# A change to a kernel

A Trainium2 kernel in Tile. Each change is traced through the code before it is run; then its result is given, and at the end why.

## The inputs

From the reference program:

~~~python
kernel_name = 'mk_adj_resnorm_d2_adj_256_fabafa'
def setup_inputs(seed: int = 0):
    np.random.seed(seed)
    _w = jnp.asarray
    def _rec_inputs():
        import jax
        import jax.numpy as jnp
        _gk = jax.random.key(seed)
        x = -0.0002928 + 1 * jax.random.normal(jax.random.fold_in(_gk, 1), (16, 1024, 256), jnp.float32)
        _a = jax.random.bernoulli(jax.random.fold_in(_gk, 2), 0.03125, (1024, 1024))
        _a = jnp.logical_or(_a, jnp.swapaxes(_a, -1, -2))
        _a = jnp.logical_or(_a, jnp.eye(1024, dtype=bool))
        _af = _a.astype(jnp.float32)
        _af = _af * jax.random.uniform(jax.random.fold_in(_gk, 3), (1024, 1024), jnp.float32, 0.05, 5.06092)
        adj = _af
        return x, adj
    x, adj = _rec_inputs()
    def _L0_gnn_setup():
        import jax, jax.numpy as jnp
        import numpy as np
        HEADS = 4
        key = jax.random.key(seed)
        k1, k2, k3 = jax.random.split(key, 3)
        B, N, C = (16, 1024, 256)
        x = jax.random.normal(k1, (B, N, C), dtype=jnp.float32)
        para = jnp.ones((1, C, 32, 32), dtype=jnp.float32)
        adj = jax.random.normal(k2, (N, N), dtype=jnp.float32)
        kv_w = jax.random.normal(k3, (C, 2 * C), dtype=jnp.float32) * 0.02
        return {'x': x, 'para': para, 'adj': adj, 'kv_w': kv_w}
    _L0_gnn_all = _L0_gnn_setup()
    _L0_gnn_in = {k: v for k, v in _L0_gnn_all.items() if k in ('para', 'kv_w', )}
    del _L0_gnn_all
    def _L1_gnn_setup():
        import jax, jax.numpy as jnp
        import numpy as np
        EPS = 1e-05
        def _batchnorm(x, gamma, beta):
            mu = jnp.mean(x, axis=0)
            var = jnp.var(x, axis=0)
            return (x - mu) * jax.lax.rsqrt(var + EPS) * gamma + beta
        key = jax.random.key(seed)
        ks = jax.random.split(key, 4)
        b, n, d, h, o = (32, 2048, 256, 512, 256)
        features = jax.random.normal(ks[0], (b, n, d), dtype=jnp.float32)
        A = jax.random.uniform(ks[1], (n, n), dtype=jnp.float32)
        lim1 = float(np.sqrt(6.0 / (d + h)))
        W1 = jax.random.uniform(ks[2], (h, d), minval=-lim1, maxval=lim1, dtype=jnp.float32)
        b1 = jnp.zeros((h,), jnp.float32)
        lim2 = float(np.sqrt(6.0 / (h + o)))
        W2 = jax.random.uniform(ks[3], (o, h), minval=-lim2, maxval=lim2, dtype=jnp.float32)
        b2 = jnp.zeros((o,), jnp.float32)
        g1 = jnp.ones((h,), jnp.float32)
        be1 = jnp.zeros((h,), jnp.float32)
        g2 = jnp.ones((o,), jnp.float32)
        be2 = jnp.zeros((o,), jnp.float32)
        return {'features': features, 'A': A, 'W1': W1, 'b1': b1, 'g1': g1, 'be1': be1, 'W2': W2, 'b2': b2, 'g2': g2, 'be2': be2}
    _L1_gnn_all = _L1_gnn_setup()
    _L1_gnn_in = {k: v for k, v in _L1_gnn_all.items() if k in ('W1', 'b1', 'g1', 'be1', 'W2', 'b2', 'g2', 'be2', )}
    del _L1_gnn_all
    return {
        "x": x,
        "adj": adj,
        "L0_gnn_para": _L0_gnn_in["para"],
        "L0_gnn_kv_w": _L0_gnn_in["kv_w"],
        "L1_gnn_W1": _L1_gnn_in["W1"],
        "L1_gnn_b1": _L1_gnn_in["b1"],
        "L1_gnn_g1": _L1_gnn_in["g1"],
        "L1_gnn_be1": _L1_gnn_in["be1"],
        "L1_gnn_W2": _L1_gnn_in["W2"],
        "L1_gnn_b2": _L1_gnn_in["b2"],
        "L1_gnn_g2": _L1_gnn_in["g2"],
        "L1_gnn_be2": _L1_gnn_in["be2"],
    }
~~~

## The kernel

This version passes the check below. Parts that the changes do not touch are left out, as marked.

~~~python
from contextlib import ExitStack
import numpy as np
import concourse.bass as bass
import concourse.tile as tile
from concourse import mybir
from concourse.masks import make_identity
from concourse._compat import with_exitstack
F32 = mybir.dt.float32
I32 = mybir.dt.int32
AF = mybir.ActivationFunctionType
ALU = mybir.AluOpType
AX = mybir.AxisListType
PSUM = bass.MemoryType.PSUM
DRAM = bass.MemoryType.DRAM
P = 128
HALF = 512
EPS = 1e-5
# ... lines 18 to 35 left out
):
    nc = tc.nc
    B, N, C = x.shape
    H = 4
    D = C // H
    NCH = N // P
    CC = C // P
    FH = W1.shape[0]
    HC = FH // P
    scale = float((1.0 + 1e-06) / (np.sqrt(D) + 1e-06))
    const = ctx.enter_context(tc.tile_pool(name="g_const", bufs=1))
    small = ctx.enter_context(tc.tile_pool(name="g_small", bufs=4))
    dram = ctx.enter_context(tc.tile_pool(name="g_scratch", bufs=1, space=DRAM))
    ps_s = ctx.enter_context(tc.tile_pool(name="g_ps_s", bufs=2, space=PSUM))
    ps_t = ctx.enter_context(tc.tile_pool(name="g_ps_t", bufs=2, space=PSUM))
    ps_o = ctx.enter_context(tc.tile_pool(name="g_ps_o", bufs=2, space=PSUM))
    def tile_s(name):
        return ps_s.tile([P, N], F32, tag="s", name=name)
    def tile_t(name):
        return ps_t.tile([P, HALF], F32, tag="t", name=name)
    def tile_o(name):
        return ps_o.tile([P, D], F32, tag="o", name=name)
    x1_d = [dram.tile([P, NCH, C], F32, tag=f"x1_{b}", name=f"x1_{b}") for b in range(B)]
# ... lines 59 to 67 left out
    def rsqrt(dst, src, eps):
        n = dst.shape[1]
        if eps:
            nc.gpsimd.tensor_scalar(dst, src, eps, None, ALU.add)
            src = dst
        nc.gpsimd.tensor_tensor(dst, src, mhalf[:, :n], ALU.pow)
    def layernorm(t, name):
        st = small.tile([P, NCH, 6], F32, tag="ln_st", name=f"st_{name}")
        mv = small.tile([P, NCH, 2], F32, tag="ln_mv", name=f"mv_{name}")
        rstd = small.tile([P, NCH], F32, tag="ln_rs", name=f"rs_{name}")
        for n in range(NCH):
            nc.vector.bn_stats(st[:, n, :], t[:, n, :])
            nc.vector.bn_aggr(mv[:, n, :], st[:, n, :])
        rsqrt(rstd, mv[:, :, 1], EPS)
        for n in range(NCH):
            nc.vector.tensor_scalar(
                t[:, n, :], t[:, n, :], mv[:, n, 0:1], rstd[:, n : n + 1], ALU.subtract, ALU.mult
            )
# ... lines 86 to 98 left out
    with (
        tc.tile_pool(name="g_l0c", bufs=1) as l0c,
        tc.tile_pool(name="g_xp", bufs=3) as xp,
        tc.tile_pool(name="g_xTp", bufs=2) as xTp,
        tc.tile_pool(name="g_crp", bufs=1) as crp,
        tc.tile_pool(name="g_wgp", bufs=NCH) as wgp,
        tc.tile_pool(name="g_qkv", bufs=2) as qkv,
        tc.tile_pool(name="g_pp", bufs=3) as pp,
        tc.tile_pool(name="g_ptp", bufs=3) as ptp,
    ):
        para_s = l0c.tile([P, CC, N], F32, name="para_s")
        kvw_s = l0c.tile([P, CC, 2 * C], F32, name="kvw_s")
        st = {}
# ... lines 112 to 120 left out
        def prologue(b):
            s = st[b]
            xt = s["x"]
            steps = []
            def step(f, *a):
                steps.append((f, a))
            def begin():
                s["xT"] = xTp.tile([P, CC, N], F32, tag="xT", name=f"xT_{b}")
                csum = small.tile([P, NCH], F32, tag="csum", name=f"csum_{b}")
                nc.vector.tensor_reduce(csum, xt, AX.X, ALU.add)
                s["ncol"] = small.tile([P, NCH], F32, tag="ncol", name=f"ncol_{b}")
                nc.vector.tensor_scalar(s["ncol"], csum, -1.0 / C, None, ALU.mult)
# ... lines 133 to 138 left out
                nc.vector.tensor_copy(s["xT"][:, c, half * HALF : (half + 1) * HALF], pt)
# ... lines 140 to 150 left out
                w = wgp.tile([P, N], F32, tag="wg", name=f"wg_{b}_{n}")
# ... lines 152 to 157 left out
            def graph_mm(c, part):
                if part == 0:
                    s["pg"] = tile_s(f"pg_{b}_{c}")
                    if c == 0:
                        s["qT"] = qkv.tile([P, CC, N], F32, tag="qT", name=f"qT_{b}")
                ps = s["pg"]
                for n in range(4 * part, 4 * part + 4):
                    for half in range(2):
                        hs = slice(half * HALF, (half + 1) * HALF)
                        nc.tensor.matmul(
                            ps[:, hs], xt[:, n, c * P : (c + 1) * P], s["wg", n][:, hs],
                            start=(n == 0), stop=(n == NCH - 1),
                        )
                if part == 1:
                    q = s["qT"][:, c, :]
                    nc.vector.scalar_tensor_tensor(
                        q, ps, -scale, para_s[:, c, :], op0=ALU.mult, op1=ALU.mult
                    )
                    nc.scalar.activation(q, q, AF.Relu)
# ... lines 177 to 254 left out
        def outputs(i):
# ... lines 256 to 265 left out
            if h == H - 1 and n == NCH - 1:
                layernorm(s["x"], f"l0_{b}")
                nc.gpsimd.dma_start(x1_d[b], s["x"])
                del st[b]
# ... lines 270 to 274 left out
        for i in range(len(units)):
# ... lines 276 to 284 left out
            if pending:
                f, a = pending.pop(0)
# ... lines 287 to 293 left out
    def transpose_weights(src, dst, rows, colsn, pool):
        t = pool.tile([P, rows // P, colsn], F32, name=f"wl_{rows}")
        nc.sync.dma_start(t, src.rearrange("(r p) c -> p r c", p=P))
        for c in range(colsn // P):
            pt = tile_t(f"pw_{rows}_{c}")
# ... lines 299 to 303 left out
    with (
        tc.tile_pool(name="g_wl", bufs=1) as wl,
        tc.tile_pool(name="g_ah", bufs=1) as ah,
        tc.tile_pool(name="g_x1p", bufs=3) as x1p,
        tc.tile_pool(name="g_aggp", bufs=2) as aggp,
        tc.tile_pool(name="g_hp", bufs=2) as hp,
    ):
# ... lines 311 to 318 left out
        for n in range(NCH):
            blk = adj_s[:, n, n * P : (n + 1) * P]
            nc.vector.tensor_add(blk, blk, ident)
            nc.vector.scalar_tensor_tensor(
                scr, blk, 1.0, ident, op0=ALU.mult, op1=ALU.mult, accum_out=diag[:, n : n + 1]
# ... lines 324 to 334 left out
        rsqrt(dinv, deg, 0.0)
        for n in range(NCH):
            nc.vector.tensor_scalar(adj_s[:, n, :], adj_s[:, n, :], dinv[:, n : n + 1], None, ALU.mult)
        for m in range(NCH):
            for half in range(2):
                pt = tile_t(f"pah_{m}_{half}")
# ... lines 341 to 344 left out
                nc.vector.tensor_scalar(
                    ahT[:, m, half * HALF : (half + 1) * HALF], pt, dinv[:, m : m + 1], None, ALU.mult
                )
        agg = {}
        def aggregate(b):
            xt = x1p.tile([P, NCH, C], F32, tag="x1", name=f"x1l_{b}")
            nc.sync.dma_start(xt, x1_d[b])
            t = aggp.tile([P, CC, N], F32, tag="agg", name=f"agg_{b}")
            for c in range(CC):
                ps = tile_s(f"pagg_{b}_{c}")
                for m in range(NCH):
                    for half in range(2):
                        hs = slice(half * HALF, (half + 1) * HALF)
                        nc.tensor.matmul(
                            ps[:, hs], xt[:, m, c * P : (c + 1) * P], ahT[:, m, hs],
# ... lines 360 to 363 left out
        def linear1(b):
            t = agg.pop(b)
            ht = hp.tile([P, HC, N], F32, tag="h", name=f"hw_{b}")
            for k in range(HC):
                ps = tile_s(f"ph_{b}_{k}")
                for c in range(CC):
                    for half in range(2):
                        hs = slice(half * HALF, (half + 1) * HALF)
# ... lines 372 to 375 left out
                nc.scalar.activation(ht[:, k, :], ps, AF.Identity, bias=cols["b1"][:, k : k + 1])
                for half in range(2):
                    nc.vector.bn_stats(
                        bn1_st[:, k, 2 * b + half, :], ht[:, k, half * HALF : (half + 1) * HALF]
# ... lines 380 to 387 left out
    def batchnorm_coeffs(stats, gamma, k, name):
        mv = const.tile([P, k, 2], F32, name=f"{name}_mv")
        sg = const.tile([P, k], F32, name=f"{name}_sg")
        for j in range(k):
            nc.vector.bn_aggr(mv[:, j, :], stats[:, j].rearrange("p a s -> p (a s)"))
        rsqrt(sg, mv[:, :, 1], EPS)
        nc.vector.tensor_mul(sg, sg, gamma)
        return mv, sg
    with tc.tile_pool(name="g_o2p", bufs=1) as o2p:
# ... lines 397 to 399 left out
        with tc.tile_pool(name="g_hl", bufs=3) as hl:
            mv1, sg1 = batchnorm_coeffs(bn1_st, cols["g1"], HC, "bn1")
            for b in range(B):
                ht = hl.tile([P, HC, N], F32, tag="hl", name=f"hl_{b}")
                nc.sync.dma_start(ht, h_d[b])
                for k in range(HC):
                    nc.vector.tensor_scalar(
                        ht[:, k, :], ht[:, k, :], mv1[:, k, 0:1], sg1[:, k : k + 1],
                        ALU.subtract, ALU.mult,
                    )
                    nc.scalar.activation(
                        ht[:, k, :], ht[:, k, :], AF.Relu, bias=cols["be1"][:, k : k + 1]
                    )
                for c in range(CC):
                    ps = tile_s(f"po2_{b}_{c}")
                    for k in range(HC):
                        for half in range(2):
                            hs = slice(half * HALF, (half + 1) * HALF)
# ... lines 418 to 421 left out
                    nc.scalar.activation(
                        o2T[b][:, c, :], ps, AF.Identity, bias=cols["b2"][:, c : c + 1]
                    )
                    for half in range(2):
                        nc.vector.bn_stats(
                            bn2_st[:, c, 2 * b + half, :],
                            o2T[b][:, c, half * HALF : (half + 1) * HALF],
                        )
        with tc.tile_pool(name="g_fin", bufs=4) as fin:
            mv2, sg2 = batchnorm_coeffs(bn2_st, cols["g2"], CC, "bn2")
            for b in range(B):
                xt = fin.tile([P, NCH, C], F32, tag="xf", name=f"xf_{b}")
                nc.sync.dma_start(xt, x1_d[b])
                for c in range(CC):
                    o = o2T[b][:, c, :]
                    nc.vector.tensor_scalar(
                        o, o, mv2[:, c, 0:1], sg2[:, c : c + 1], ALU.subtract, ALU.mult
                    )
                    nc.scalar.activation(o, o, AF.Identity, bias=cols["be2"][:, c : c + 1])
                for pair in range(NCH // 2):
                    pt = tile_t(f"pf_{b}_{pair}")
                    for j in range(2):
                        n = 2 * pair + j
# ... lines 445 to 449 left out
                    xs = xt[:, 2 * pair : 2 * pair + 2, :].rearrange("p n c -> p (n c)")
                    nc.vector.tensor_add(xs, pt, xs)
                layernorm(xt, f"l1_{b}")
                nc.gpsimd.dma_start(out[b].rearrange("(n p) c -> p n c", p=P), xt)
# ... lines 454 to 471 left out
):
    nc = tc.nc
    B, N, C = x.shape
    H = 4
    D = C // H
    NCH = N // P
    CC = C // P
    FH = W1.shape[0]
    HC = FH // P
    scale = float((1.0 + 1e-06) / (np.sqrt(D) + 1e-06))
    const = ctx.enter_context(tc.tile_pool(name="const", bufs=1))
    small = ctx.enter_context(tc.tile_pool(name="small", bufs=4))
    dram = ctx.enter_context(tc.tile_pool(name="scratch", bufs=1, space=DRAM))
# ... lines 485 to 491 left out
    def tile_s(name):
        return psum["s"].tile([P, N], F32, tag="s", name=name)
    def tile_t(name):
        return psum["t"].tile([P, HALF], F32, tag="t", name=name)
    def tile_o(name):
        return psum["o"].tile([P, HALF], F32, tag="o", name=name)
    x1_d = [dram.tile([P, NCH, C], F32, tag=f"x1_{b}", name=f"x1_{b}") for b in range(B)]
    c_d = [dram.tile([1, N], F32, tag=f"c_{b}", name=f"c_{b}") for b in range(B)]
    dinv_d = dram.tile([1, N], F32, tag="dinv", name="dinv")
    den_d = [dram.tile([H, HALF], F32, tag=f"den_{g}", name=f"den_{g}") for g in range(2 * B)]
# ... lines 502 to 510 left out
    def rsqrt(dst, src, eps):
        n = dst.shape[1]
        if eps:
            nc.gpsimd.tensor_scalar(dst, src, eps, None, ALU.add)
            src = dst
        nc.gpsimd.tensor_tensor(dst, src, mhalf[:, :n], ALU.pow)
    def layernorm(t, name):
        st = small.tile([P, NCH, 6], F32, tag="ln_st", name=f"st_{name}")
        mv = small.tile([P, NCH, 2], F32, tag="ln_mv", name=f"mv_{name}")
        rstd = small.tile([P, NCH], F32, tag="ln_rs", name=f"rs_{name}")
        for n in range(NCH):
            nc.vector.bn_stats(st[:, n, :], t[:, n, :])
            nc.vector.bn_aggr(mv[:, n, :], st[:, n, :])
        rsqrt(rstd, mv[:, :, 1], EPS)
        for n in range(NCH):
# ... lines 526 to 531 stand in the diff
            if b is None:
                nc.vector.tensor_add(dst, ps, src)
            else:
                nc.vector.scalar_tensor_tensor(dst, ps, b, src, op0=ALU.add, op1=ALU.add)
        up, low = bias or (None, None)
        def p1():
            t["a"] = bank(f"a_{name}")
            mm(1, t["a"], True)
            t["p1"] = temps("p1", name)
            nc.scalar.copy(t["p1"], t["a"])
# ... lines 542 to 546 left out
        def p2():
            mm(2, t["a"], False)
            if up is None:
                nc.scalar.copy(out[0], t["a"])
            else:
                nc.scalar.activation(out[0], t["a"], AF.Identity, bias=up)
# ... lines 553 to 577 left out
    H0, H1 = slice(0, HALF), slice(HALF, N)
    C0, C1 = slice(0, P), slice(P, C)
    M0, M1 = slice(0, NCH // 2), slice(NCH // 2, NCH)
# ... lines 581 to 589 left out
    xp = ctx.enter_context(tc.tile_pool(name="xp", bufs=3))
    graph = ExitStack()
    crp = graph.enter_context(tc.tile_pool(name="crp", bufs=1))
    wgp = graph.enter_context(tc.tile_pool(name="wgp", bufs=NCH))
    adjp = graph.enter_context(tc.tile_pool(name="adjp", bufs=1))
    xTp = graph.enter_context(tc.tile_pool(name="xTp", bufs=1))
    r_all = const.tile([P, B * H, 4, 2], F32, name="r_all")
    with (
        tc.tile_pool(name="l0c", bufs=1) as l0c,
        tc.tile_pool(name="qkv", bufs=2) as qkv,
# ... lines 600 to 606 stand in the diff
        kvw_s = l0c.tile([P, CC, 2 * C], F32, name="kvw_s")
        st = {}
        def load_x(b):
            t = xp.tile([P, NCH, C], F32, tag="x", name=f"x_{b}")
            src = x[b].rearrange("(n p) c -> p n c", p=P)
            if b == 0:
                for n in range(0, NCH, 4):
                    nc.sync.dma_start(t[:, n : n + 4, :], src[:, n : n + 4, :])
            else:
                nc.sync.dma_start(t, src)
            st[b] = {"x": t}
# ... lines 618 to 626 left out
        def prologue(b):
            s = st[b]
            xt = s["x"]
            first, steps, side = [], [], []
            def step(f, *a):
                steps.append((f, a))
            def begin():
                csum = small.tile([P, NCH], F32, tag="csum", name=f"csum_{b}")
                nc.vector.tensor_reduce(csum, xt, AX.X, ALU.add)
                s["ccol"] = small.tile([P, NCH], F32, tag="ccol", name=f"ccol_{b}")
                nc.vector.tensor_scalar(s["ccol"], csum, 1.0 / C, None, ALU.mult)
                if b == 0:
                    return
                ncol = small.tile([P, NCH], F32, tag="ncol", name=f"ncol_{b}")
                nc.vector.tensor_scalar(ncol, csum, -1.0 / C, None, ALU.mult)
                nc.sync.dma_start(c_d[b].rearrange("o (n p) -> p (o n)", p=P), ncol)
# ... lines 643 to 650 stand in the diff
                for j in range(4):
# ... lines 652 to 658 stand in the diff
                    hs = slice(half * HALF, (half + 1) * HALF)
                    for c in range(CC):
                        nc.tensor.matmul(
                            s["crow"][:, hs], ncmat, s["xT"][:, c, hs],
                            start=(c == 0), stop=(c == CC - 1),
                        )
            def weights_abs(n):
                w = wgp.tile([P, N], F32, tag="wg", name=f"wg_{b}_{n}")
                nc.scalar.activation(w, s["crow"], AF.Abs, bias=s["ccol"][:, n : n + 1])
                s["wg", n] = w
            def weights_tanh(n):
                w = s["wg", n]
                nc.scalar.activation(w, w, AF.Tanh, scale=0.5)
            def weights_adj(n):
                w = s["wg", n]
# ... lines 674 to 693 stand in the diff
                    q, ps, -scale, para_s[:, c, hs], op0=ALU.mult, op1=ALU.mult
                )
                nc.scalar.activation(q, q, AF.Relu)
            def graph_first(n):
                if n == 0:
                    both = tile_s("pg_0_0")
                    s["pg"] = [both[:, H0], both[:, H1], tile_o("pg_0_1_0"), tile_o("pg_0_1_1")]
                    s["qT"] = qkv.tile([P, CC, N], F32, tag="qT", name="qT_0")
                for c in range(CC):
                    for half, hs in enumerate((H0, H1)):
                        nc.tensor.matmul(
                            s["pg"][2 * c + half], xt[:, n, c * P : (c + 1) * P], s["wg", n][:, hs],
                            start=(n == 0), stop=(n == NCH - 1),
                        )
                if n == NCH - 1:
                    for c in range(CC):
                        for half, hs in enumerate((H0, H1)):
                            queries(c, hs, s["pg"][2 * c + half])
            def keys(kc, half):
                if kc == 0 and half == 0:
                    s["kT"] = qkv.tile([P, CC, N], F32, tag="kT", name=f"kT_{b}")
                ps = tile_t(f"pk_{b}_{kc}_{half}")
                hs = slice(half * HALF, (half + 1) * HALF)
                for c in range(CC):
                    nc.tensor.matmul(
                        ps, kvw_s[:, c, kc * P : (kc + 1) * P], s["xT"][:, c, hs],
                        start=(c == 0), stop=(c == CC - 1),
                    )
                nc.scalar.copy(s["kT"][:, kc, hs], ps)
            def values(pair):
                if pair == 0:
                    s["v"] = qkv.tile([P, NCH, C], F32, tag="v", name=f"v_{b}")
                pt = tile_t(f"pv_{b}_{pair}")
                for j in range(2):
                    n = 2 * pair + j
                    for c in range(CC):
                        nc.tensor.matmul(
# ... lines 731 to 751 stand in the diff
                side.append((weights_abs, (n,)))
                side.append((weights_tanh, (n,)))
                if n:
                    side.append((weights_adj, (n - 1,)))
            side.append((weights_adj, (NCH - 1,)))
            return first, steps, side
        PAIRS = H // 2
        units = [
            (b, pr, qh, m) for b in range(B) for pr in range(PAIRS) for qh in range(2)
# ... lines 761 to 765 left out
        def scores(i):
            b, pr, qh, m = units[i]
            qT, kT = st[b]["qT"], st[b]["kT"]
            ps = tile_s(f"ps_{i}")
            for kh in range(2):
                for hd in range(2):
                    r = slice(hd * D, (hd + 1) * D)
                    ks = slice(m * P + kh * D, m * P + (kh + 1) * D)
                    nc.tensor.matmul(
                        ps[kh * D : (kh + 1) * D, hd * HALF : (hd + 1) * HALF], kT[r, pr, ks],
                        qT[r, pr, qh * HALF : (qh + 1) * HALF], start=True, stop=True,
# ... lines 777 to 780 left out
        def outputs(i):
            b, pr, qh, m = units[i]
            s, p = st[b], A.pop(i)
            if m == 0:
                G[b, pr, qh] = {
                    "po": [tile_o(f"po_{i}_{kh}") for kh in range(2)],
                    "acc": accp.tile([P, N], F32, tag="acc", name=f"acc_{i}"),
                }
            g = G[b, pr, qh]
            for hd in range(2):
                h = 2 * pr + hd
                for kh in range(2):
                    r = slice(kh * D, (kh + 1) * D)
                    nc.tensor.matmul(
                        g["po"][kh][hd * D : (hd + 1) * D, :], s["v"][r, m, h * D : (h + 1) * D],
                        p[r, hd * HALF : (hd + 1) * HALF], start=(m == 0), stop=(m == NCH - 1),
# ... lines 797 to 799 left out
            elif m == 1:
                nc.vector.tensor_add(g["acc"], g.pop("p0"), p)
            else:
                nc.vector.tensor_add(g["acc"], g["acc"], p)
            if m == NCH - 1:
                k = (b * PAIRS + pr) * 2 + qh
                g["oT"] = op.tile([P, HALF], F32, tag="oT", name=f"oT_{k}")
                nc.scalar.copy(g["oT"], g["po"][0])
                nc.vector.tensor_add(g["oT"], g["po"][1], g["oT"])
        def normalise(b, pr):
            k = b * PAIRS + pr
            den = tile_t(f"den_{k}")
            for i in range(4):
                nc.tensor.matmul(
                    den[i * 32 : (i + 1) * 32, :], ones[:, :32],
                    G[b, pr, i // 2]["acc"][:, (i % 2) * HALF : (i % 2 + 1) * HALF],
                    start=True, stop=True,
                )
            row = rdp.tile([P, HALF], F32, tag="drow", name=f"drow_{k}")
            nc.scalar.copy(row, den)
            for i in range(4):
                nc.sync.dma_start(den_d[k][i : i + 1, :], row[i * 32 : i * 32 + 1, :])
            for qh in range(2):
                col = small.tile([P, 4, 2], F32, tag="dcol", name=f"dcol_{k}_{qh}")
# ... lines 824 to 828 left out
                G[b, pr, qh]["col"] = col
        def residual(b, pr, qh):
            g, s = G.pop((b, pr, qh)), st[b]
            k = (b * PAIRS + pr) * 2 + qh
            nc.vector.reciprocal(r_all[:, k], g["col"])
            pt = tile_t(f"poT_{k}")
            for j in range(4):
                nc.tensor.transpose(
                    pt[:, j * P : (j + 1) * P], g["oT"][:, j * P : (j + 1) * P], ident
                )
            o = rdp.tile([P, 4, 2, D], F32, tag="o", name=f"o_{k}")
            nc.vector.tensor_mul(
                o, pt.rearrange("p (n h d) -> p n h d", h=2, d=D),
                r_all[:, k].unsqueeze(3).to_broadcast([P, 4, 2, D]),
# ... lines 843 to 852 stand in the diff
            del fs[:k]
        aht = {}
        wl = {}
        dg = const.tile([P, 7, NCH], F32, name="dg")
        rows, diag, colh, deg, dinv = dg[:, 0], dg[:, 1], dg[:, 2:4], dg[:, 4], dg[:, 5]
        scr = const.tile([P, P], F32, name="scr")
        def load_weights():
            t = xTp.tile([P, CC, N], F32, tag="xT", name="wl")
            wl["w1"] = t[:, 0, :].rearrange("p (r c) -> p r c", c=C)
# ... lines 862 to 864 left out
        def transpose_weights():
# ... lines 866 to 868 left out
            for c in range(CC):
                pt = tile_t(f"pw1_{c}")
# ... lines 871 to 875 left out
            for pair in range(HC // 2):
                pt = tile_t(f"pw2_{pair}")
                for j in range(2):
                    k = 2 * pair + j
# ... lines 880 to 884 left out
                nc.vector.tensor_copy(
                    wl["w2T"][:, 2 * pair : 2 * pair + 2, :].rearrange("p k c -> p (k c)"), pt
                )
        def adjacency_diagonal():
            for n in range(NCH):
                nc.vector.scalar_tensor_tensor(
                    scr, adj_s[:, n, n * P : (n + 1) * P], 1.0, ident,
                    op0=ALU.mult, op1=ALU.mult, accum_out=diag[:, n : n + 1],
                )
        def adjacency_rows(n):
            nc.vector.tensor_reduce(rows[:, n : n + 1], adj_s[:, n, :], AX.X, ALU.add)
        def transpose_adjacency(m, half):
            if half == 0:
                aht[m] = wgp.tile([P, N], F32, tag="wg", name=f"ahT_{m}")
            pt = tile_t(f"pah_{m}_{half}")
# ... lines 900 to 903 left out
            nc.scalar.activation(
                aht[m][:, half * HALF : (half + 1) * HALF], pt, AF.Identity,
                accum_out=colh[:, half, m : m + 1],
            )
        def degrees():
# ... lines 909 to 912 left out
            rsqrt(dinv, deg, 0.0)
# ... lines 914 to 920 left out
        def scale_adjacency(m):
            nc.vector.scalar_tensor_tensor(
                aht[m], aht[m], dinv[:, m : m + 1], aht["row"], op0=ALU.mult, op1=ALU.mult
            )
        def adjacency_sums(i):
            if i == 0:
                aht["T"] = adjp.tile([P, 4, NCH // 2, HALF], F32, tag="adj", name="aT")
            lo, hi = aht[i], aht[i + NCH // 2]
            right_sums(
                nc.vector, [aht["T"][:, q, i, :] for q in range(4)],
                lo[:, H0], lo[:, H1], hi[:, H0], hi[:, H1],
            )
        x1l = {}
        def load_x1l(b):
            x1l[b] = xp.tile([P, NCH, C], F32, tag="x", name=f"x1l_{b}")
            nc.sync.dma_start(x1l[b], x1_d[b])
        agg = {}
        def aggregate_first(m):
            if m == 0:
                agg[0] = xTp.tile([P, CC, N], F32, tag="xT", name="agg_0")
                agg["ps"] = [tile_s(f"pagg_{c}") for c in range(CC)]
            for c in range(CC):
                for hs in (H0, H1):
                    nc.tensor.matmul(
                        agg["ps"][c][:, hs], x1l[0][:, m, c * P : (c + 1) * P], aht[m][:, hs],
                        start=(m == 0), stop=(m == NCH - 1),
                    )
            if m == NCH - 1:
                for c in range(CC):
                    nc.scalar.copy(agg[0][:, c, :], agg["ps"][c])
# ... lines 951 to 958 stand in the diff
            next_first, next_steps, next_side = prologue(1)
# ... lines 960 to 966 stand in the diff
                if n:
# ... lines 968 to 984 stand in the diff
                6: [(transpose_adjacency, (m, h)) for m in (4, 5) for h in (0, 1)],
                8: [(transpose_adjacency, (m, h)) for m in (6, 7) for h in (0, 1)],
                5: [(load_x1l, (0,))],
                7: [(load_x1l, (1,))],
                9: [(degrees, ())],
                10: [(transpose_weights, ())],
                12: [(add_identity, ())],
# ... lines 992 to 1001 stand in the diff
                for i in bursts[j]:
                    scores(i)
                if u == 0:
                    steps, side = next_steps, next_side
# ... lines 1006 to 1045 stand in the diff
        mv = const.tile([P, k, 2], F32, name=f"{name}_mv")
        sg = const.tile([P, k], F32, name=f"{name}_sg")
        sh = const.tile([P, k], F32, name=f"{name}_sh")
        def coefficients(j):
            g, s = sg[:, j : j + 1], sh[:, j : j + 1]
            nc.vector.bn_aggr(mv[:, j, :], stats[:, j].rearrange("p a s -> p (a s)"))
            rsqrt(g, mv[:, j, 1:2], EPS)
            nc.gpsimd.tensor_tensor(g, g, gamma[:, j : j + 1], ALU.mult)
            nc.gpsimd.tensor_tensor(s, mv[:, j, 0:1], g, ALU.mult)
            nc.gpsimd.tensor_tensor(s, beta[:, j : j + 1], s, ALU.subtract)
        return coefficients, sg, sh
    with (
        tc.tile_pool(name="ps8", bufs=8, space=PSUM) as ps8,
        tc.tile_pool(name="strt", bufs=1) as strt,
        tc.tile_pool(name="strs", bufs=2) as strs,
        tc.tile_pool(name="aggp", bufs=1) as aggp,
        tc.tile_pool(name="hp", bufs=2) as hp,
# ... lines 1063 to 1065 left out
    ):
        def bank(name):
            return ps8.tile([P, HALF], F32, tag="bank", name=name)
        def temps(k):
            return lambda key, name: strt.tile([P, HALF], F32, tag=f"{key}{k}", name=f"{key}_{name}")
        bn1_st = strt.tile([P, HC, 2 * B, 6], F32, name="bn1_st")
        wS = strt.tile([P, 4, C], F32, name="wS")
        F0, F1 = slice(0, C), slice(C, FH)
# ... lines 1074 to 1078 left out
        def x1_sums(b):
            x1S[b] = strs.tile([P, 4, NCH // 2, P], F32, tag="x1S", name=f"x1S_{b}")
            xt = x1l[b]
            left_sums(
                nc.gpsimd, [x1S[b][:, i] for i in range(4)],
                xt[:, M0, C0], xt[:, M1, C0], xt[:, M0, C1], xt[:, M1, C1],
            )
        def aggregate(b):
            pool, tag = (aggp, "agg") if b % 2 else (xTp, "xT")
            t = agg[b] = pool.tile([P, CC, N], F32, tag=tag, name=f"agg_{b}")
            xt, S, aT = x1l[b], x1S[b], aht["T"]
            def mm(k, ps, start):
                for i in range(NCH // 2):
                    lo, hi = aht[i], aht[i + NCH // 2]
                    left, right = {
                        1: (xt[:, i, C0], lo[:, H0]),
                        2: (xt[:, i + NCH // 2, C0], hi[:, H0]),
                        3: (S[:, 3, i, :], hi[:, H1]),
                        4: (xt[:, i + NCH // 2, C1], aT[:, 3, i, :]),
# ... lines 1098 to 1105 left out
            out = (t[:, 0, H0], t[:, 0, H1], t[:, 1, H0], t[:, 1, H1])
            return products(f"agg{b}", bank, out, mm, temps("a"), None)
        def linear1(b):
            t = agg.pop(b)
            ht = hp.tile([P, HC, N], F32, tag="h", name=f"hw_{b}")
            tT = strs.tile([P, 4, HALF], F32, tag="tT", name=f"tT_{b}")
            right_sums(
                nc.vector, [tT[:, i, :] for i in range(4)],
                t[:, 0, H0], t[:, 0, H1], t[:, 1, H0], t[:, 1, H1],
            )
            steps = []
            for g in range(2):
                up, low = g, 2 + g
                def mm(k, ps, start, g=g):
                    f0 = slice(g * P, (g + 1) * P)
                    f1 = slice(C + g * P, C + (g + 1) * P)
                    left, right = {
                        1: (w1T[:, 0, f0], t[:, 0, H0]),
                        2: (w1T[:, 1, f0], t[:, 1, H0]),
                        3: (wS[:, 3, f0], t[:, 1, H1]),
# ... lines 1126 to 1131 left out
                places = ((up, H0, 0), (up, H1, 1), (low, H0, 0), (low, H1, 1))
                out = [ht[:, k, hs] for k, hs, _ in places]
                bias = (cols["b1"][:, up : up + 1], cols["b1"][:, low : low + 1])
                steps += products(f"h{b}_{g}", bank, out, mm, temps("h"), bias)
                def stats(places=places, out=out):
                    for (k, _, half), o in zip(places, out):
                        nc.vector.bn_stats(bn1_st[:, k, 2 * b + half, :], o)
                steps.append(stats)
            steps.append(lambda: nc.gpsimd.dma_start(h_d[b], ht))
            return steps
# ... lines 1142 to 1155 left out
        def run_linear(steps, k):
            while steps and k:
                name = steps[0].__name__
                steps.pop(0)()
                k -= name.startswith("p")
            while steps and not steps[0].__name__.startswith("p"):
                steps.pop(0)()
        x1_sums(1)
        lin = linear1(0)
        for b in range(1, B):
# ... lines 1166 to 1174 left out
            steps = aggregate(b)
            for i, step in enumerate(steps):
                step()
                if i == len(steps) - 1 and b < B - 1:
# ... lines 1179 to 1186 left out
        def scale_shift1(h, k):
            nc.scalar.activation(
                h, h, AF.Relu, bias=sh1[:, k : k + 1], scale=sg1[:, k : k + 1]
            )
        t = agg.pop(B - 1)
        ht = hp.tile([P, HC, N], F32, tag="h", name=f"hw_{B - 1}")
        for k in range(HC):
            ps = [bank(f"ph_{k}_{half}") for half in range(2)]
            for c in range(CC):
                for half, hs in enumerate((H0, H1)):
# ... lines 1197 to 1202 left out
            for half, hs in enumerate((H0, H1)):
                nc.scalar.activation(
                    ht[:, k, hs], ps[half], AF.Identity, bias=cols["b1"][:, k : k + 1]
                )
                nc.vector.bn_stats(bn1_st[:, k, 2 * (B - 1) + half, :], ht[:, k, hs])
# ... lines 1208 to 1213 left out
    with tc.tile_pool(name="o2p", bufs=1) as o2p:
# ... lines 1215 to 1219 left out
        def load_x1(b, pool, tag):
            xf[b] = pool.tile([P, NCH, C], F32, tag=tag, name=f"xf_{b}")
            nc.sync.dma_start(xf[b], x1_d[b])
        coefficients2, sg2, sh2 = batchnorm(bn2_st, cols["g2"], cols["be2"], CC, "bn2")
        with (
            tc.tile_pool(name="hl", bufs=2) as hl,
# ... lines 1226 to 1228 left out
        ):
# ... lines 1230 to 1235 left out
            for b in range(B):
# ... lines 1237 to 1241 left out
                h = hs_of.pop(b)
                for c in range(CC):
                    ps = tile_s(f"po2_{b}_{c}")
                    for k in range(HC):
                        for hs in (H0, H1):
# ... lines 1247 to 1250 left out
                    if b == B - 1 and c == CC - 1:
                        for hs in (H0, H1):
                            nc.scalar.activation(
                                o2T[b][:, c, hs], ps[:, hs], AF.Identity,
                                bias=cols["b2"][:, c : c + 1],
# ... lines 1256 to 1260 left out
                    for half, hs in enumerate((H0, H1)):
                        nc.vector.bn_stats(bn2_st[:, c, 2 * b + half, :], o2T[b][:, c, hs])
# ... lines 1263 to 1267 left out
        with (
            tc.tile_pool(name="fin2", bufs=4) as fin2,
            tc.tile_pool(name="ps_held", bufs=3, space=PSUM) as ps_held,
            tc.tile_pool(name="ps_sum", bufs=2, space=PSUM) as ps_sum,
# ... lines 1272 to 1274 left out
        ):
            for b in range(3, 7):
                load_x1(b, fin2, "xf")
            def scale_shift(b):
                for hs in (H0, H1) if b == 0 else (slice(0, N),):
                    for c in range(CC):
                        o = o2T[b][:, c, hs]
                        nc.scalar.activation(
                            o, o, AF.Identity, bias=sh2[:, c : c + 1], scale=sg2[:, c : c + 1]
                        )
            held = {}
            def add_x1(b, pair):
                if b not in held:
                    held[b] = ps_held.tile([P, N], F32, tag="held", name=f"held_{b}")
                nc.tensor.matmul(
                    held[b][:, (pair - 2) * HALF : (pair - 1) * HALF], ident,
                    xf[b][:, 2 * pair : 2 * pair + 2, :].rearrange("p n c -> p (n c)"),
                    start=True, stop=False, skip_group_check=True,
                )
            def residual2(b):
                xt = xf[b]
                st = small.tile([P, NCH, 6], F32, tag="ln_st", name=f"st_l1_{b}")
                for pair in range(2):
                    pt = ps_sum.tile([P, HALF], F32, tag="sum", name=f"pf_{b}_{pair}")
                    for j in range(2):
                        n = 2 * pair + j
# ... lines 1301 to 1325 left out
                rstd, nmr, dif, var = (w[:, k, :] for k in range(4))
# ... lines 1327 to 1338 left out
            def finish(b, rstd, nmr):
                xt, hx = xf.pop(b), held.pop(b)
# ... lines 1341 to 1365 left out
def kernel_body(tc: tile.TileContext, *args):
    with tc.tile_pool(name="flag", bufs=1, space=DRAM) as flag:
# ... lines 1368 to 1377 left out
def kernel(**inputs):
# ... lines 1379 to 1385 left out
    for name in _INS:
        a = _np.ascontiguousarray(inputs[name])
        arrays[f"in_{name}_dram"] = a
        args.append(nc.dram_tensor(f"in_{name}_dram", a.shape, _mybir.dt.from_np(a.dtype), kind="ExternalInput").ap())
    for i, (shape, dtype) in enumerate(_OUTS):
        dt = _mybir.dt.from_np(_np.dtype(dtype))
        args.append(nc.dram_tensor(f"out_{i}_dram", shape, dt, kind="ExternalOutput").ap())
# ... lines 1393 to 1396 left out
~~~

## The check

Each version is built for the chip and then run in the instruction-level simulator with its race detector on. The run must end, and the outputs must be finite and agree with the reference within bounds. A version can fail by a data race, a semaphore race, a deadlock, NaN or inf, wrong values, a read of memory that it has not written, or a refusal by the build. The simulator fills memory that was never written with NaN and refuses most reads of bytes that still belong to an earlier tile. Tile gives a tile its slot at its first write; tiles of one tag take their slots in the order in which the code first writes them, while other ready work may be reordered; a deadlock over slots is found when the kernel is built.

## Change 1, to the kernel above

~~~diff
--- before.py
+++ after.py
@@ -526,6 +526,25 @@
             nc.vector.tensor_scalar(
                 t[:, n, :], t[:, n, :], mv[:, n, 0:1], rstd[:, n : n + 1], ALU.subtract, ALU.mult
             )
+    def layernorm_steps(t, name):
+        st = small.tile([P, NCH, 6], F32, tag="ln_st", name=f"st_{name}")
+        mv = small.tile([P, NCH, 2], F32, tag="ln_mv", name=f"mv_{name}")
+        rstd = small.tile([P, NCH], F32, tag="ln_rs", name=f"rs_{name}")
+        nmr = small.tile([P, NCH], F32, tag="ccol", name=f"nm_{name}")
+        def statistics():
+            for n in range(NCH):
+                nc.vector.bn_stats(st[:, n, :], t[:, n, :])
+                nc.vector.bn_aggr(mv[:, n, :], st[:, n, :])
+            rsqrt(rstd, mv[:, :, 1], EPS)
+            nc.gpsimd.tensor_tensor(nmr, mv[:, :, 0], rstd, ALU.mult)
+            nc.gpsimd.tensor_scalar(nmr, nmr, -1.0, None, ALU.mult)
+        def apply():
+            for n in range(NCH):
+                nc.scalar.activation(
+                    t[:, n, :], t[:, n, :], AF.Identity,
+                    bias=nmr[:, n : n + 1], scale=rstd[:, n : n + 1],
+                )
+        return statistics, apply
     def products(name, bank, out, mm, temps, bias):
         t = {}
         def add(dst, ps, src, b):
@@ -600,7 +619,7 @@
         tc.tile_pool(name="pp", bufs=4) as pp,
         tc.tile_pool(name="accp", bufs=2) as accp,
         tc.tile_pool(name="rdp", bufs=1) as rdp,
-        tc.tile_pool(name="op", bufs=3) as op,
+        tc.tile_pool(name="op", bufs=4) as op,
     ):
         adj_s = adjp.tile([P, NCH, N], F32, tag="adj", name="adj_s")
         para_s = pap.tile([P, CC, N], F32, tag="pa", name="para_s")
@@ -643,8 +662,6 @@
                 s["crow"] = crp.tile([P, N], F32, tag="crow", name=f"crow_{b}")
                 nc.sync.dma_start(s["crow"], c_d[b][0].partition_broadcast(P))
             def transpose_x(c, half):
-                if c == 0 and half == 0 and b:
-                    begin()
                 if c == 0 and half == 0:
                     s["xT"] = xTp.tile([P, CC, N], F32, tag="xT", name=f"xT_{b}")
                 pt = tile_t(f"pxT_{b}_{c}_{half}")
@@ -652,7 +669,8 @@
                     nc.tensor.transpose(
                         pt[:, j * P : (j + 1) * P], xt[:, 4 * half + j, c * P : (c + 1) * P], ident
                     )
-                nc.vector.tensor_copy(s["xT"][:, c, half * HALF : (half + 1) * HALF], pt)
+                copy = nc.scalar.copy if half and b else nc.vector.tensor_copy
+                copy(s["xT"][:, c, half * HALF : (half + 1) * HALF], pt)
             def row_of_means():
                 s["crow"] = tile_s("crow_0")
                 for half in range(2):
@@ -674,20 +692,18 @@
                 nc.vector.scalar_tensor_tensor(
                     w, w, 1.0, adj_s[:, n, :], op0=ALU.subtract, op1=ALU.mult
                 )
-            def graph_mm(c, half, part):
-                if part == 0:
-                    s["pg"] = tile_t(f"pg_{b}_{c}_{half}")
-                    if c == 0 and half == 0:
+            def graph_mm(c, n):
+                if n == 0:
+                    s["pg"] = tile_s(f"pg_{b}_{c}")
+                    if c == 0:
                         s["qT"] = qkv.tile([P, CC, N], F32, tag="qT", name=f"qT_{b}")
-                ps = s["pg"]
-                hs = slice(half * HALF, (half + 1) * HALF)
-                for n in (2 * part, 2 * part + 1):
+                for hs in (H0, H1):
                     nc.tensor.matmul(
-                        ps, xt[:, n, c * P : (c + 1) * P], s["wg", n][:, hs],
+                        s["pg"][:, hs], xt[:, n, c * P : (c + 1) * P], s["wg", n][:, hs],
                         start=(n == 0), stop=(n == NCH - 1),
                     )
-                if part == 3:
-                    queries(c, hs, ps)
+                if n == NCH - 1:
+                    queries(c, slice(0, N), s["pg"])
             def queries(c, hs, ps):
                 q = s["qT"][:, c, hs]
                 nc.vector.scalar_tensor_tensor(
@@ -731,21 +747,20 @@
                             pt[:, j * C : (j + 1) * C], s["xT"][:, c, n * P : (n + 1) * P],
                             kvw_s[:, c, C : 2 * C], start=(c == 0), stop=(c == CC - 1),
                         )
-                nc.vector.tensor_copy(
-                    s["v"][:, 2 * pair : 2 * pair + 2, :].rearrange("p n c -> p (n c)"), pt
-                )
+                copy = nc.scalar.copy if pair % 2 and b else nc.vector.tensor_copy
+                copy(s["v"][:, 2 * pair : 2 * pair + 2, :].rearrange("p n c -> p (n c)"), pt)
             for i in range(2 * CC):
                 first.append((transpose_x, (i // 2, i % 2) if b else (i % 2, i // 2)))
             if b == 0:
                 first += [(begin, ()), (row_of_means, ())]
+            else:
+                first.insert(0, (begin, ()))
             for i in range(4):
                 step(values, i)
                 step(keys, i // 2, i % 2)
-            for c in range(CC):
-                for half in range(2):
-                    for part in range(4):
-                        if b:
-                            step(graph_mm, c, half, part)
+            for c in range(CC if b else 0):
+                for n in range(NCH):
+                    step(graph_mm, c, n)
             for n in range(NCH if b == 0 else 0):
                 step(graph_first, n)
             for n in range(NCH):
@@ -843,10 +858,13 @@
             )
             xs = s["x"][:, 4 * qh : 4 * qh + 4, pr * P : (pr + 1) * P]
             nc.gpsimd.tensor_tensor(xs, xs, o.rearrange("p n h d -> p n (h d)"), ALU.add)
+        def statistics_x1(b):
+            statistics, st[b]["ln"] = layernorm_steps(st[b]["x"], f"l0_{b}")
+            statistics()
         def finish_x1(b):
-            xt = st.pop(b)["x"]
-            layernorm(xt, f"l0_{b}")
-            nc.gpsimd.dma_start(x1_d[b], xt)
+            s = st.pop(b)
+            s["ln"]()
+            nc.gpsimd.dma_start(x1_d[b], s["x"])
         def run(fs, k):
             for f, a in fs[:k]:
                 f(*a)
@@ -951,8 +969,6 @@
         BURST = 2
         bursts = [range(i, i + BURST) for i in range(0, len(units), BURST)]
         PERB = PER // BURST
-        FULL = (0, 4, 6, 8, 10, 12)
-        SIDE = {13: 2, 14: 2, 15: 2, 1: 2, 2: 2, 3: 2}
         with tc.manual_schedule(engines={mybir.EngineType.PE, mybir.EngineType.Activation, mybir.EngineType.DVE}):
             first, steps, side = prologue(0)
             run(first, 6)
@@ -960,7 +976,7 @@
             for _ in range(8):
                 run(steps, 1)
                 run(side, 2)
-            run(next_first, 4)
+            run(next_first, 5)
             for n in range(NCH):
                 run(side, 2)
                 run(steps, 1)
@@ -968,17 +984,18 @@
                     run(next_side, 3)
             run(next_side, 99)
             run(next_steps, 8)
-            full, sums, late = {}, {}, {}
+            full, sums, late = [], [], []
             def back(j):
                 for i in bursts[j]:
                     outputs(i)
                 b, pr, qh, m = units[bursts[j][-1]]
                 if m == NCH - 1 and qh == 1:
-                    sums.setdefault(j + 1, []).append((normalise, (b, pr)))
+                    sums.append((normalise, (b, pr)))
                     for q in range(2):
-                        full.setdefault(j + 5, []).append((residual, (b, pr, q)))
+                        full.append((residual, (b, pr, q)))
                     if pr == PAIRS - 1:
-                        late.setdefault(j + 6, []).append((finish_x1, (b,)))
+                        late.append((statistics_x1, (b,)))
+                        late.append((finish_x1, (b,)))
             last = {
                 0: [(transpose_adjacency, (m, h)) for m in (0, 1) for h in (0, 1)],
                 4: [(transpose_adjacency, (m, h)) for m in (2, 3) for h in (0, 1)],
@@ -992,10 +1009,13 @@
                 15: [(scale_adjacency, (0,))],
             }
             before_last = {
-                6: [(adjacency_rows, (n,)) for n in (0, 1, 2)] + [(load_weights, ())],
-                8: [(adjacency_rows, (n,)) for n in (3, 4, 5)],
-                10: [(adjacency_rows, (n,)) for n in (6, 7)],
-                12: [(adjacency_diagonal, ())],
+                6: [(load_weights, ())],
+                8: [(adjacency_rows, (n,)) for n in (0, 1, 2, 3)],
+                10: [(adjacency_rows, (4,))],
+                11: [(adjacency_rows, (5,))],
+                12: [(adjacency_rows, (6,))],
+                13: [(adjacency_rows, (7,))],
+                15: [(adjacency_diagonal, ())],
             }
             for j in range(len(bursts)):
                 b, u = j // PERB, j % PERB
@@ -1006,40 +1026,57 @@
                     next_first, next_steps, next_side = [], [], []
                 if j:
                     back(j - 1)
-                run(late.get(j, []), 9)
                 if u == 5 and b + 2 < B:
                     load_x(b + 2)
                     next_first, next_steps, next_side = prologue(b + 2)
-                if u in FULL:
-                    if u >= 10:
-                        run(next_first, 1)
-                    for _ in range(4 if b or u > 4 else 0):
+                if u == 0:
+                    for i in range(7):
+                        if b:
+                            run(steps, 1)
+                            run(side, 1 if i < 4 else 2)
+                        if i == 1:
+                            run(sums, 1)
+                        if i in (2, 3, 5):
+                            run(full, 1)
+                    run(side, 99)
+                    run(full, 1)
+                elif u == 4:
+                    run(late, 1)
+                    keys_last = steps[:1] if b else []
+                    del steps[: len(keys_last)]
+                    for n in range(NCH):
                         run(steps, 1)
-                        if u <= 4:
-                            run(side, 2)
-                    if u >= 10:
-                        run(next_first, 1)
-                    run(full.get(j, []), 9)
-                elif u > 12:
-                    run(next_side, SIDE[u])
-                else:
-                    run(side, SIDE.get(u, 0))
+                        if n == 3:
+                            run(late, 1)
+                    run(keys_last, 1)
+                elif u == 8:
+                    run(next_first, 3)
+                    for n in range(NCH):
+                        run(steps, 1)
+                        if n == 3:
+                            run(next_first, 2)
+                    run(sums, 1)
+                elif u > 8:
+                    run(next_side, 2)
                 if b == B - 2:
                     run(before_last.get(u, []), 9)
                 if b == B - 1:
                     run(last.get(u, []), 9)
-                run(sums.get(j, []), 9)
+                    if u == 12:
+                        run(full, 2)
             j = len(bursts)
             back(j - 1)
             for m in range(NCH):
                 if m + 1 < NCH:
                     scale_adjacency(m + 1)
                 aggregate_first(m)
-                run(sums.get(j + m - 1, []), 9)
-                run(full.get(j + m, []), 9)
+                if m == 1:
+                    run(sums, 1)
+                if m == 4:
+                    run(full, 2)
             for i in range(NCH // 2):
                 adjacency_sums(i)
-            run(late.get(j + 5, []), 9)
+            run(late, 2)
     attention_psum.close()
     w1T, w2T = wl["w1T"], wl["w2T"]
     def batchnorm(stats, gamma, beta, k, name):
~~~

### Trace

**Step 1. The hunks, in order.**
- a. New `layernorm_steps`: tags `ln_st`, `ln_mv`, `ln_rs`, and `nmr` under tag `ccol` in `small` (4 bufs). `apply` runs on ScalarE.
- b. `op` goes from 3 to 4 bufs (tag `oT`).
- c. `begin()` leaves `transpose_x`.
- d. The `xT` copy goes to ScalarE when `half and b`.
- e. `graph_mm(c, n)` takes `tile_s` [128,1024], tag `s`, instead of `tile_t`. `queries` covers all of N.
- f. The `v` copy goes to ScalarE for odd pairs when `b`.
- g. `first` gains `begin` (5 entries for b>0). `steps` is 8 values/keys plus 16 `graph_mm`.
- h. `statistics_x1` is new, and `finish_x1` calls the stored `apply`.
- i. `FULL` and `SIDE` are removed, and `run(next_first, 5)` replaces 4.
- j. `full`, `sums`, `late` become queues.
- k. `before_last` is respread.
- l. The per-burst schedule and the tail are rewritten.

**Step 2. Constants.** Units per batch are 2·2·8 = 32 and `BURST = 2`, so PERB = 16, matching keys up to 15 in `last`. `back(j-1)` finishes a pair when the burst ends with m=7, qh=1. That is burst 7 (pr 0, issued at u=8) and burst 15 (pr 1, issued at u=0 of the next batch). `side` holds 8+8+8 = 24 entries.

**Step 3. Are steps and side all consumed?** At batch b, `steps` belongs to prologue(b+1), built at u=5 of batch b-1.
- u=8 of b-1: `next_first` 3+2 = 5 entries.
- u=9..15: `next_side` 7·2 = 14 entries.
- u=0 of b: steps 0..6 (values0, keys00, values1, keys01, values2, keys10, values3), and side 4·1+3·2 = 10, total 24.
- u=4: `keys_last` is keys11, then 8 `graph_mm(0,n)`, then keys11.
- u=8: 8 `graph_mm(1,n)`. Total 7+1+16 = 24.
- b=0: the preamble ran `run(next_steps, 8)` and `run(next_side, 99)`. `keys_last` is empty, u=4 runs c=0 and u=8 runs c=1.
- b=15: the printed reset leaves empty lists, though its condition line is left out.

Every `qT`, `kT` and `v` write of batch b+1 is issued before u=0 of b+1.

**Step 4. Single-slot and exact-slot tags.**
- `xT` (1 buf): the last reader of xT(b+1) is keys11 at u=4, and xT(b+2) is first written at u=8.
- `wl` uses tag `xT` at b=14, u=6, after keys11(15) at u=4. No prologue(16) exists.
- `wg` (8 bufs): wg(b+1) is last read at u=8 and wg(b+2) is first written at u=9. For b=15, `ahT_0` is written at u=0, after graph_mm(15) at u=8 of b=14.
- `crow` (1 buf): last read by `weights_abs` at u=0, rewritten by `begin` at u=8.

Each release precedes the next first write in issue order.

**Step 5. Does the later `normalise` starve `acc`?** `accp` has 2 bufs. For pr 0, acc(q0) and acc(q1) are read by `normalise` in `run(sums, 1)` at the end of u=8. G for (pr1,q0) is made in `back(8)` at u=9, after it. For pr 1, `normalise` runs at u=0, i=1, and the next acc comes at u=1. Both slots are free in time.

**Step 6. `oT` with 4 bufs.** oT is written at u=4, 8, 12 and 0. For b<15 all four residuals run at the next u=0: i=2, 3, 5 and the final `run(full, 1)`. Four tiles are live at u=0, equal to the bufs, and the next oT comes at u=4. The pr1 residuals (third and fourth) follow `normalise` at i=1, so `g["col"]` exists. `dcol_` also has four live tiles in 4 bufs, two from u=8 and two from u=0.
For b=15, `run(full, 2)` at u=12 clears pr0 after its u=8 `normalise`. The tail runs `sums` at m=1, `full` at m=4 and `late` last. The growth is 2 KiB per partition. The SBUF total cannot be formed because pools are left out.

**Step 7. Do residuals write x before its graph reads?** `residual(b)` adds into `s["x"]` in batch b or b+1, while the graph and `begin` read x(b) in earlier batches. `statistics_x1(b)` at u=4 follows all four residuals at u=0. `finish_x1` at n==3 finds `st[b]["ln"]` already set. `xp` has 3 bufs: x(b-1) is stored at u=4, and `load_x(b+2)` comes at u=5, with x(b) and x(b+1) live. At b=15, `load_x1l(0)` at u=5 takes x13's slot, free since batch 14. `load_x1l(1)` at u=7 takes x14's, freed by `finish_x1` at u=4. The slot count holds at three.

**Step 8. `nmr` under tag `ccol`.** Both are [128,8] fp32. The writes are ccol(b+2) at u=8, read until the next u=0, and nm at u=4, read within u=4. At most two of 4 slots are live. The arithmetic is x·rstd + (−mean·rstd), the same normalisation. The Trainium skill, "ScalarE: Activation LUTs", gives `func(scale * in + bias)` with per-partition pointer operands. The GpSimd operands `mv`, `rstd` and `nmr` are all SBUF tiles. Tile orders the GpSimd chain and the ScalarE read by tile access.

**Step 9. `pg` under tag `s`.** At u=4, `scores(i)` has just written two `s` tiles, and then `pg` needs a slot. A score tile is released by its exp in lines 777-780, left out but inside `scores`, before `pg` in issue order. Does anything between `pg`'s first write and its release need another `s` slot? At u=4 the loop interleaves only `finish_x1` (ScalarE, DMA). At u=8 it interleaves only `transpose_x` (tag `t`). `queries` at n=7 frees `pg` inside the same burst, with no cycle.
In the preamble, `run(next_first, 5)` adds no `s` use. Each matmul writes `[:, hs]`, 512 fp32, one bank. H0 and H1 are separate banks, each with `start=(n == 0)`. The Trainium skill, "PSUM — Partial Sum Buffer", states that `first_mm` clears only the bank holding the output, so the two groups are independent. `scalar_tensor_tensor` has one PSUM input, [128,1024], against `para_s[:, c, 0:N]` of equal shape.

**Step 10. ScalarE copies.** Each `pt` tile has a single reader, and ScalarE may read PSUM. The fp32 destination is in SBUF.

**Step 11. `before_last`.** Rows 0-3 run at u=8, rows 4-7 at u=10..13 and the diagonal at u=15 of b=14. All eight `rows` columns and `diag` are written before `degrees` at u=9 of b=15. `run(..., 9)` covers each list.

**Step 12. Weighing.** No fault was found in the printed lines. The queues drain exactly, and the tight tags (`oT` 4 of 4, `dcol` 4 of 4, `xp` 3 of 3, `xT` 1) are released before their next first write. The riskiest new access is `s["pg"] = tile_s(...)` sharing slots with the scores, closed by `queries(c, slice(0, N), s["pg"])` at `n == NCH - 1`. The open point is SBUF room for the fourth `oT`, which would show as a build refusal. The forecast is a pass.

Verdict before the run: it passes the check (chance of passing: 80 in 100).

### Result

The version passed the check. It also gave the right result on a Trainium2 chip.

## Why change 1 passed

A near version deadlocked:

~~~text
DeadlockException: Deadlock detected!
Tile x_3_1311 (needed by I-1312, InstDMACopy from kernel.py::635) is waiting for a slot of tag 'x' of pool 'xp' (bufs=3); all of that tag's slots are held by x_0_207, x_1_212, x_2_655.
Tile oT_3_1020 (needed by I-1021, InstTensorCopy from kernel.py::822) is waiting for a slot of tag 'oT' of pool 'op' (bufs=3); all of that tag's slots are held by oT_0_606, oT_1_729, oT_2_909.
Tile den_1_1038 (needed by I-1039, InstMatmult from kernel.py::828) is waiting for a slot of tag 't' of pool 'ps_t' (bufs=2); all of that tag's slots are held by pk_2_0_0_1033, pv_2_0_1024.
[cut]
~~~

From that version to this one:

~~~diff
--- before.py
+++ after.py
@@ -620,5 +620,5 @@
         tc.tile_pool(name="accp", bufs=2) as accp,
         tc.tile_pool(name="rdp", bufs=1) as rdp,
-        tc.tile_pool(name="op", bufs=3) as op,
+        tc.tile_pool(name="op", bufs=4) as op,
     ):
         adj_s = adjp.tile([P, NCH, N], F32, tag="adj", name="adj_s")
@@ -1063,4 +1063,6 @@
                 if b == B - 1:
                     run(last.get(u, []), 9)
+                    if u == 12:
+                        run(full, 2)
             j = len(bursts)
             back(j - 1)
~~~

The tightest place is tag `oT`. `outputs` first writes one `oT` at u=4, 8, 12 and 0, and only `residual` frees it. Below the last batch, `full` is drained only at `u == 0`, and `back(j - 1)` writes the fourth tile before those `run(full, 1)` calls. Four tiles are live, and `tc.tile_pool(name="op", bufs=4)` gives exactly four.

The rule comes from the code and the message. Tile gives a slot at first write, and `tc.manual_schedule` keeps PE, Activation and DVE in written order. A first write therefore cannot wait on a reader issued after it when that reader sits behind work that needs the blocked engine. Here the transposes of `residual` follow the `den` matmuls on PE, and `den` needs a `t` slot that only copies issued after the `oT` write can free.

With `bufs=3`, the message shows `oT_3_1020` waiting while `oT_0_606`, `oT_1_729` and `oT_2_909` hold all slots; their residuals come later. The waits of `x_3_1311` and `den_1_1038` likely follow from that: x_0 is freed only by `finish_x1`, after the residuals, and the copies freeing `pk_2_0_0_1033` and `pv_2_0_1024` come after the stuck write. A deadlock over slots is found at build, and such a deadlock gives no program for a chip.

The passing kernel also had `bufs=3`. It ran residuals at `j + 5`, at u=12 and u=4. At u=4, two pr1 tiles plus the new one made three.

`run(full, 2)` at `u == 12` keeps the last batch's queue drained. Without it the tail's `run(full, 2)` would leave both pr1 residuals unissued (not run).

The trace in hindsight. Step 6 decided it: four `oT` tiles live at u=0 against 4 bufs, with `run(full, 2)` at u=12 for the last batch. One remark in step 3 is false: the condition of the reset to empty lists is printed. The reset is line 1006, directly after `steps, side = next_steps, next_side` under `if u == 0:`, so it runs in every batch. The step's conclusion for b=15 holds.

Several steps rested on left-out lines. Step 2 assumed 32 units per batch, step 9 the exp that frees a score tile, and step 11 what `degrees` reads. Step 6's `dcol` count and step 7's choice of slot for `load_x1l` were inferred.

The pass settles SBUF room for the fourth `oT` and the absence of a slot cycle on tag `s` with `pg`. The chip run gave the right result.

To carry over. When a change under a fixed engine order postpones the step that reads and frees a tile, count that tag's live tiles at the latest first write before the reader, and compare with `bufs`. Check too that the last batch and the tail drain the postponed queue.
